# A change to a kernel

A Trainium2 kernel in Tile for eight cores. Each change is traced through the code before it is run; then its result is given, and at the end why.

## The inputs

From the reference program:

~~~python
kernel_name = 'mk_metaformer_d1_conv_nchw96_cbf418'
~~~

The reference program's inputs, by name, type and shape, before any split over the cores:

~~~text
x: bfloat16 [4, 96, 256, 256]
L0_conv_Wv: bfloat16 [96, 96]
L0_conv_bv: bfloat16 [96]
L0_conv_Wqk: bfloat16 [192, 96]
L0_conv_bqk: bfloat16 [192]
L0_conv_Wm1: bfloat16 [2, 256]
L0_conv_bm1: bfloat16 [256]
L0_conv_Wm2: bfloat16 [256, 3]
L0_conv_bm2: bfloat16 [3]
L0_conv_Wdw: bfloat16 [96, 1, 5, 5]
L0_conv_bdw: bfloat16 [96]
L0_conv_Wp: bfloat16 [96, 96]
L0_conv_bp: bfloat16 [96]
L0_ffn_W1: bfloat16 [384, 96]
L0_ffn_b1: bfloat16 [384]
L0_ffn_W2: bfloat16 [96, 384]
L0_ffn_b2: bfloat16 [96]
~~~

## The kernel

This version passes the check below.

~~~python
import numpy as np
import concourse.bass as bass
from concourse import mybir
from concourse.replica_groups import get_cc_xor_peer_info
BF = mybir.dt.bfloat16
F16 = mybir.dt.float16
F32 = mybir.dt.float32
I16 = mybir.dt.int16
ALU = mybir.AluOpType
ACT = mybir.ActivationFunctionType
AX = mybir.AxisListType
C = 96
HID = 384
NB = 16
T = 2048
SCALE = 32.0 ** -0.5
CHUNKS = [(s,) for s in range(16)]
EARLY = {"x", "sqa", "rb", "vc", "q", "k", "vt", "P", "am", "av", "ar", "at", "rf", "rbf", "Rb"}
MAGIC = 1.5 * 2.0 ** 31
def input_shard_spec():
    return {"x": (("core_a", "core_b"), None, None, None)}
def _consts():
    ident = np.eye(128, dtype=np.float32)
    d = -(np.arange(15) - 7).astype(np.float32)
    v = np.sign(d) * np.log1p(np.abs(d))
    rel = np.stack([np.repeat(v, 15), np.tile(v, 15)]).astype(np.float32)
    p = np.arange(128)
    my, mx, w2 = (p % 64) // 8, p % 8, p // 64
    n = np.arange(64)
    ny, nx = n // 8, n % 8
    same_c = ((mx[:, None] < 4) == (nx[None] < 4)) | (w2[:, None] == 0)
    same_r = (my[:, None] < 4) == (ny[None] < 4)
    sel = np.zeros((128, 16, 32), np.float32)
    for j in range(16):
        sel[p, j, 2 * j + w2] = 1.0
    flags = np.zeros((2, 128), np.float32)
    flags[1] = 1.0
    return ident, rel, same_c.astype(np.float32), (~same_r).astype(np.float32), sel, flags
def kernel(tc, ins, outs):
    nc = tc.nc
    out = outs[0]
    x = ins["x"]
    hh = nc.sync.partition_id() % 2
    hh = nc.sync.snap(hh)
    ident_c, rel_c, samec_c, diffr_c, sel_c, flags_c = _consts()
    d_ident = nc.inline_tensor(ident_c, name="c_ident")
    d_rel = nc.inline_tensor(rel_c, name="c_rel")
    d_samec = nc.inline_tensor(samec_c, name="c_samec")
    d_diffr = nc.inline_tensor(diffr_c, name="c_diffr")
    d_sel = nc.inline_tensor(sel_c.reshape(128, 512), name="c_sel")
    d_flags = nc.inline_tensor(flags_c, name="c_flags")
    from contextlib import ExitStack
    es = ExitStack()
    with es:
        cp = es.enter_context(tc.tile_pool(name="consts", bufs=1))
        pp = es.enter_context(tc.tile_pool(name="psum", bufs=1, space=bass.MemoryType.PSUM))
        dp = es.enter_context(tc.tile_pool(name="dram", bufs=1, space=bass.MemoryType.DRAM))
        def W(shape, dt, tag, bufs=1):
            return (wpb if tag in EARLY else pools["late"]).tile(shape, dt, name=tag, tag=tag, bufs=bufs)
        def PS(tag=None, bufs=None, shape=(128, 512), dt=F32):
            n = int(np.prod(shape[1:]))
            v = pp.tile([128, 512 if dt == F32 else 1024], dt, name="bank", tag="bank", bufs=8)[:shape[0], :n]
            if len(shape) == 3:
                v = v.rearrange("p (a b) -> p a b", b=shape[2])
            return v
        ident = cp.tile([128, 128], BF, name="ident")
        idf16 = cp.tile([128, 128], F16, name="idf16")
        sel = cp.tile([128, 16, 32], BF, name="sel")
        flag = cp.tile([128, 1], F32, name="flag")
        nflag = cp.tile([128, 1], F32, name="nflag")
        ones = cp.tile([128, 1], BF, name="ones")
        pools = {}
        wpb = es.enter_context(tc.tile_pool(name="early", bufs=1))
        def load_rows(dst, i0, n):
            xi = x[0]
            if i0 + n <= 126:
                nc.sync.dma_start(dst, xi[:, bass.ds(hh * 128 + (2 + i0), n), :])
            elif i0 >= 126:
                nc.sync.dma_start(dst, xi[:, bass.ds(hh * (-128) + (128 + i0 - 126), n), :])
            else:
                k = 126 - i0
                load_rows(dst[:, 0:k], i0, k)
                load_rows(dst[:, k:n], 126, n - k)
        first_x = {}
        for s_ in range(2):
            first_x[s_] = W([C, T], BF, "x", 3)
            load_rows(first_x[s_][:].rearrange("c (r w) -> c r w", w=256), 2 + 8 * s_, 8)
        stage_pool = tc.tile_pool(name="stage", bufs=1)
        sp = stage_pool.__enter__()
        idst = sp.tile([128, 128], F32, name="idst")
        nc.sync.dma_start(idst[:], d_ident[:, :])
        nc.vector.tensor_copy(ident[:], idst[:])
        nc.vector.tensor_copy(idf16[:], idst[:])
        nc.vector.memset(ones[:], 1.0)
        nc.sync.dma_start(flag[:], d_flags[bass.ds(hh, 1), :].rearrange("a p -> p a"))
        nc.vector.tensor_scalar(nflag[:], flag[:], -1.0, 1.0, op0=ALU.mult, op1=ALU.add)
        wT = {}
        for nm, key, bkey, r0 in (("q", "L0_conv_Wqk", "L0_conv_bqk", 0), ("k", "L0_conv_Wqk", "L0_conv_bqk", 96), ("v", "L0_conv_Wv", "L0_conv_bv", 0)):
            raw = sp.tile([C, C], BF, name="raw" + nm)
            nc.sync.dma_start(raw[:], ins[key][r0:r0 + C, :])
            s = sp.tile([C, 1], F32, name="rs" + nm)
            nc.vector.tensor_reduce(s[:], raw[:], AX.X, ALU.add)
            nc.vector.tensor_scalar(s[:], s[:], -1.0 / C, None, op0=ALU.mult)
            cen = sp.tile([C, C], F16, name="cen" + nm)
            nc.vector.tensor_scalar(cen[:], raw[:], s[:, 0:1], None, op0=ALU.add)
            ps = PS(shape=(C, C))
            nc.tensor.matmul(ps[:], cen[:], idf16[:C, :C], start=True, stop=True)
            w = cp.tile([128, C], F16, name="wT" + nm)
            nc.vector.memset(w[C:128, :], 0.0)
            nc.vector.tensor_copy(w[:C, :], ps[:])
            br = sp.tile([C + 1, C], BF, name="br" + nm)
            nc.sync.dma_start(br[C:C + 1, :], ins[bkey][r0:r0 + C].rearrange("(a o) -> a o", a=1))
            nc.vector.tensor_copy(w[C:C + 1, :], br[C:C + 1, :])
            wT[nm] = w
        rawp = sp.tile([C, C], BF, name="rawp")
        nc.sync.dma_start(rawp[:], ins["L0_conv_Wp"][:, :])
        ps = PS(shape=(C, C))
        nc.tensor.matmul(ps[:], rawp[:], ident[:C, :C], start=True, stop=True)
        wpT = cp.tile([128, C], BF, name="wpT")
        nc.vector.memset(wpT[C:128, :], 0.0)
        nc.vector.tensor_copy(wpT[:C, :], ps[:])
        bdw = sp.tile([C, 1], BF, name="bdw")
        nc.sync.dma_start(bdw[:], ins["L0_conv_bdw"][:].rearrange("(o a) -> o a", a=1))
        bpr = sp.tile([C, 1], BF, name="bpr")
        nc.sync.dma_start(bpr[:], ins["L0_conv_bp"][:].rearrange("(o a) -> o a", a=1))
        ps = PS(shape=(C, 1))
        nc.tensor.matmul(ps[:], wpT[:C, :], bdw[:], start=True, stop=True)
        cvec = cp.tile([C, 1], F32, name="cvec")
        nc.vector.tensor_tensor(cvec[:], ps[:], bpr[:], op=ALU.add)
        def q_mul_tile(dst_f16, src):
            nc.vector.tensor_copy(dst_f16, src)
            nc.vector.tensor_scalar(dst_f16.bitcast(I16), dst_f16.bitcast(I16), MAGIC, MAGIC, op0=ALU.add, op1=ALU.subtract)
        w1T = cp.tile([128, HID], F16, name="w1T")
        nc.vector.memset(w1T[C:128, :], 0.0)
        w2T = cp.tile([128, 3, C], F16, name="w2T")
        for i in range(3):
            r = sp.tile([128, C], BF, name="w1r%d" % i)
            nc.sync.dma_start(r[:], ins["L0_ffn_W1"][i * 128:(i + 1) * 128, :])
            rq = sp.tile([128, C], F16, name="w1q%d" % i)
            q_mul_tile(rq[:], r[:])
            ps = PS(shape=(C, 128), dt=F16)
            nc.tensor.transpose(ps[:], rq[:], idf16[:])
            nc.vector.tensor_copy(w1T[:C, i * 128:(i + 1) * 128], ps[:])
        r = sp.tile([C, HID], BF, name="w2r")
        nc.sync.dma_start(r[:], ins["L0_ffn_W2"][:, :])
        rq = sp.tile([C, HID], F16, name="w2q")
        q_mul_tile(rq[:], r[:])
        for i in range(3):
            ps = PS(shape=(128, C), dt=F16)
            nc.tensor.transpose(ps[:], rq[:, i * 128:(i + 1) * 128], idf16[:C, :C])
            nc.vector.tensor_copy(w2T[:, i, :], ps[:])
        b1 = cp.tile([128, 3], F32, name="b1")
        b2 = cp.tile([C, 1], F32, name="b2")
        b1r = sp.tile([128, 3], BF, name="b1r")
        nc.sync.dma_start(b1r[:], ins["L0_ffn_b1"][:].rearrange("(i p) -> p i", p=128))
        b1h = sp.tile([128, 4], F16, name="b1h")
        nc.vector.tensor_copy(b1h[:, 0:3], b1r[:])
        b2r = sp.tile([C, 1], BF, name="b2r")
        nc.sync.dma_start(b2r[:], ins["L0_ffn_b2"][:].rearrange("(p a) -> p a", a=1))
        nc.vector.tensor_copy(b1h[:C, 3:4], b2r[:])
        nc.vector.tensor_scalar(b1h[:, 0:3].bitcast(I16), b1h[:, 0:3].bitcast(I16), MAGIC, MAGIC, op0=ALU.add, op1=ALU.subtract)
        nc.vector.tensor_scalar(b1h[:C, 3:4].bitcast(I16), b1h[:C, 3:4].bitcast(I16), MAGIC, MAGIC, op0=ALU.add, op1=ALU.subtract)
        nc.vector.tensor_copy(b1[:], b1h[:, 0:3])
        nc.vector.tensor_copy(b2[:], b1h[:C, 3:4])
        relt = sp.tile([2, 225], F32, name="relt")
        nc.sync.dma_start(relt[:], d_rel[:, :])
        wm1r = sp.tile([2, 256], BF, name="wm1r")
        nc.sync.dma_start(wm1r[:], ins["L0_conv_Wm1"][:, :])
        wm1 = sp.tile([2, 256], F32, name="wm1")
        nc.vector.tensor_copy(wm1[:], wm1r[:])
        bm1r = sp.tile([128, 2], BF, name="bm1r")
        nc.sync.dma_start(bm1r[:], ins["L0_conv_bm1"][:].rearrange("(i p) -> p i", p=128))
        bm1 = sp.tile([128, 2], F32, name="bm1")
        nc.vector.tensor_copy(bm1[:], bm1r[:])
        wm2r = sp.tile([128, 2, 3], BF, name="wm2r")
        nc.sync.dma_start(wm2r[:], ins["L0_conv_Wm2"][:, :].rearrange("(i p) h -> p i h", p=128))
        wm2 = sp.tile([128, 2, 3], F16, name="wm2")
        nc.vector.tensor_copy(wm2[:], wm2r[:])
        bm2r = sp.tile([128, 3], BF, name="bm2r")
        nc.sync.dma_start(bm2r[:], ins["L0_conv_bm2"][:].partition_broadcast(128))
        hid = sp.tile([128, 2, 15, 15], F32, name="hid")
        for i in range(2):
            ps = PS(shape=(128, 225))
            nc.tensor.matmul(ps[:], wm1[:, i * 128:(i + 1) * 128], relt[:], start=True, stop=True)
            nc.scalar.activation(hid[:, i].rearrange("p a b -> p (a b)"), ps[:], ACT.Relu, bias=bm1[:, i:i + 1])
        h8 = sp.tile([128, 2, 2, 8, 15, 8], F16, name="h8")
        for b0 in range(8):
            nc.vector.tensor_copy(h8[:, 0, :, b0], hid[:, :, :, b0:b0 + 8])
            nc.vector.tensor_tensor(h8[:, 1, :, b0], hid[:, :, :, b0:b0 + 8], h8[:, 0, :, b0], op=ALU.subtract)
        mc = sp.tile([128, 64], F32, name="mc")
        mr_ = sp.tile([128, 64], F32, name="mr_")
        nc.sync.dma_start(mc[:], d_samec[:, :])
        nc.sync.dma_start(mr_[:], d_diffr[:, :])
        EB = cp.tile([128, 4, 3, 64], BF, name="EB")
        def bias_table():
            psb = PS(shape=(64, 64, 3))
            for n in range(64):
                ny, nx = n // 8, n % 8
                for i in range(4):
                    nc.tensor.matmul(psb[:, n, :], h8[:, i // 2, i % 2, 7 - nx, 7 - ny:15 - ny, :].rearrange("p a b -> p (a b)"), wm2[:, i % 2, :], start=(i == 0), stop=(i == 3))
            bsum = sp.tile([128, 64, 3], F32, name="bsum")
            nc.vector.tensor_tensor(bsum[:64], psb[:], bm2r[:64].unsqueeze(1).to_broadcast([64, 64, 3]), op=ALU.add)
            psb = PS(shape=(128, 64, 3))
            nc.tensor.matmul(psb[64:128].rearrange("p n h -> p (n h)"), idst[:64, :64], bsum[:64].rearrange("p n h -> p (n h)"), start=True, stop=True)
            nc.vector.tensor_copy(bsum[64:128], psb[64:128])
            bh = sp.tile([128, 3, 64], F32, name="bh")
            bt3 = sp.tile([128, 3, 64], F32, name="bt3")
            rowf = sp.tile([128, 64], F32, name="rowf")
            nc.vector.tensor_scalar(rowf[:], mr_[:], flag[:, 0:1], None, op0=ALU.mult)
            nc.vector.tensor_scalar(rowf[:], rowf[:], -1.0, 1.0, op0=ALU.mult, op1=ALU.add)
            nc.vector.tensor_copy(bh[:], bsum[:].rearrange("p n h -> p h n"))
            b3 = [128, 3, 64]
            both = sp.tile([128, 64], F32, name="both")
            nc.vector.tensor_tensor(both[:], mc[:], rowf[:], op=ALU.mult)
            nc.scalar.activation(EB[:, 0].rearrange("p h n -> p (h n)"), bh[:].rearrange("p h n -> p (h n)"), ACT.Exp)
            for i, m_ in ((1, mc), (2, rowf), (3, both)):
                nc.vector.tensor_scalar(m_[:], m_[:], 100.0, -100.0, op0=ALU.mult, op1=ALU.add)
                nc.vector.tensor_tensor(bt3[:], bh[:], m_[:].unsqueeze(1).to_broadcast(b3), op=ALU.add)
                nc.scalar.activation(EB[:, i].rearrange("p h n -> p (h n)"), bt3[:].rearrange("p h n -> p (h n)"), ACT.Exp)
        sels = sp.tile([128, 16, 32], F32, name="sels")
        nc.sync.dma_start(sels[:].rearrange("p a b -> p (a b)"), d_sel[:, :])
        nc.vector.tensor_copy(sel[:], sels[:])
        wdr = sp.tile([C, 5, 5], BF, name="wdr")
        nc.sync.dma_start(wdr[:].rearrange("c a b -> c (a b)"), ins["L0_conv_Wdw"][:, 0, :, :].rearrange("c a b -> c (a b)"))
        Z = [dp.tile([C, 6, 20, 16, 2], BF, name="Zd%d" % i) for i in range(2)]
        def put_z(i, w):
            wi = sp.tile([C, 6, 20, 16, 2], BF, name="wi%d" % i)
            for pq in range(2):
                nc.vector.tensor_copy(wi[:, :, :, :, pq], w[:, pq:pq + 6])
            nc.sync.dma_start(Z[i][:].rearrange("c d r s q -> c (d r s q)"), wi[:].rearrange("c d r s q -> c (d r s q)"))
        wz = sp.tile([C, 7, 20, 16], BF, name="wz")
        wf = wz[:].rearrange("c d r s -> c d (r s)")
        nc.vector.memset(wz[:], 0.0)
        for dx in range(5):
            for dy in range(5):
                d = 5 - dx
                o = 16 * dy
                nc.vector.tensor_copy(wf[:, d, o:o + 15 * 17 + 1:17], wdr[:, dy, dx:dx + 1].to_broadcast([C, 16]))
        put_z(0, wz)
        CW = cp.tile([128, 3, 32, 128], BF, name="CWt")
        def load_cw(zt, r0, r1, g0=0, g1=32):
            for c_ in range(3):
                for par in range(2):
                    p0 = c_ * 40 + par
                    for t in range(3):
                        d = 3 - 2 * (t - 1) - par
                        m0 = c_ * 32
                        src = zt[:, d, r0:r1].rearrange("(g c) r s q -> c r g (s q)", c=3)[c_]
                        nc.sync.dma_start(CW[p0 + 2 * r0:p0 + 2 * r1 - 1:2, t, g0:g1, m0:m0 + 32], src[:, g0:g1])
        def late_taps():
            wl = sp.tile([C, 7, 20, 16], BF, name="wl")
            nc.vector.tensor_copy(wl[:].rearrange("c d r s -> c (d r s)"), wz[:].rearrange("c d r s -> c (d r s)"))
            for (r, s) in ((14, 10), (14, 11), (15, 11), (12, 12), (13, 12), (13, 13)):
                nc.vector.tensor_scalar(wl[:, :, r, s], wl[:, :, r, s], nflag[:C, 0:1], None, op0=ALU.mult)
            wfl = sp.tile([C, 5, 5], F32, name="wfl")
            nc.vector.tensor_scalar(wfl[:], wdr[:], flag[:C, 0:1], None, op0=ALU.mult)
            for (r, s, dy) in ((12, 10, 4), (11, 11, 4), (12, 11, 3), (15, 12, 1), (16, 12, 0), (15, 13, 0)):
                for dx in range(5):
                    d = 5 - dx
                    nc.vector.tensor_tensor(wl[:, d, r, s:s + 1], wl[:, d, r, s:s + 1], wfl[:, dy, dx:dx + 1], op=ALU.add)
            put_z(1, wl)
            stage_pool.__exit__(None, None, None)
            pools["late"] = es.enter_context(tc.tile_pool(name="late", bufs=1, reuse_waits="tile"))
        Vd = dp.tile([C, 132, 2, 130], BF, name="Vd")
        CVd = [dp.tile([C, 16, 2, 128], BF, name="CVd%d" % u) for u in range(8)]
        r1d = [dp.tile([16, 128], F16, name="r1d%d" % s) for s in range(17)]
        r2d = [dp.tile([16, 128], F16, name="r2d%d" % s) for s in range(16)]
        Rd = [dp.tile([C, 64], BF, name="Rd%d" % s) for s in range(16)]
        every = [nc.dram_tensor("every%d" % c, [8, C, len(bs) * T], BF) for c, bs in enumerate(CHUNKS)]
        mhalf = cp.tile([128, 16], F32, name="mhalf")
        nc.vector.memset(mhalf[:], -0.5)
        xs_t = [cp.tile([128, T], F16, name="xs%d" % i) for i in range(2)]
        ao_t = [cp.tile([128, 8, 256], BF, name="ao%d" % i) for i in range(5)]
        cv_t = [cp.tile([128, 8, 2, 128], BF, name="cv%d" % i) for i in range(2)]
        xe = sp.tile([128, 1024], F16, name="xe")
        tt_t = [cp.tile([128, T], F16, name="tt%d" % i) for i in range(2)]
        ci_t = cp.tile([128, 32, 130], BF, name="ci")
        for t_ in xs_t + [xe]:
            nc.gpsimd.memset(t_[C:128, :].bitcast(F32), 0.0)
            nc.gpsimd.memset(t_[C:C + 1, :], 1.0)
        def clear_pads():
            nc.gpsimd.memset(CW[:].rearrange("p a b c -> p (a b c)").bitcast(F32), 0.0)
            nc.gpsimd.memset(ci_t[96:128].rearrange("p a b -> p (a b)").bitcast(F32), 0.0)
            for t_ in ao_t:
                nc.gpsimd.memset(t_[C:128].rearrange("p a b -> p (a b)").bitcast(F32), 0.0)
            for t_ in cv_t:
                nc.gpsimd.memset(t_[C:128].rearrange("p a b c -> p (a b c)").bitcast(F32), 0.0)
            for t_ in tt_t:
                nc.gpsimd.memset(t_[C:128, :].bitcast(F32), 0.0)
        cen = cp.tile([C, C], F16, name="cen")
        nc.vector.tensor_scalar(cen[:], idf16[:C, :C], 1.0 / C, None, op0=ALU.subtract)
        def evac(e, o, i):
            if e == "v":
                nc.vector.tensor_copy(o, i)
            else:
                nc.scalar.activation(o, i, ACT.Copy)
        class Stats:
            def __init__(self, xt, sq, nch, eps, dtile, tag):
                self.__dict__.update(xt=xt, sq=sq, nch=nch, eps=eps, dt=dtile, tag=tag)
            def mm(self):
                self.st = st = PS(shape=(128, 2, self.nch))
                for c in range(self.nch):
                    sl = slice(c * 128, (c + 1) * 128)
                    nc.tensor.matmul(st[:, 0, c:c + 1], self.xt[:, sl], ones[:C, :], start=True, stop=True)
                    nc.tensor.matmul(st[:, 1, c:c + 1], self.sq[:, sl], ones[:C, :], start=True, stop=True)
            def small(self):
                nch, tag, st = self.nch, self.tag, self.st
                m = W([128, 16], F32, tag + "m", 2)
                v = W([128, 16], F32, tag + "v", 2)
                self.rr = rr = W([128, 32], F16, tag + "r", 2)
                nc.vector.tensor_scalar(m[:, :nch], st[:, 0, :], 1.0 / C, None, op0=ALU.mult)
                nc.vector.tensor_tensor(v[:, :nch], m[:, :nch], m[:, :nch], op=ALU.mult)
                nc.vector.scalar_tensor_tensor(v[:, :nch], st[:, 1, :], 1.0 / C, v[:, :nch], op0=ALU.mult, op1=ALU.subtract)
                nc.vector.tensor_scalar(v[:, :nch], v[:, :nch], 0.0, self.eps, op0=ALU.max, op1=ALU.add)
                nc.gpsimd.tensor_tensor(rr[:, :nch], v[:, :nch], mhalf[:, :nch], op=ALU.pow)
            def fin(self):
                k = self.nch
                tp = PS(shape=(32, 128), dt=F16)
                nc.tensor.transpose(tp[:k, :], self.rr[:, :k], idf16[:])
                ts = W([32, 128], F16, self.tag + "t", 2)
                nc.vector.tensor_copy(ts[:k, :], tp[:k, :])
                nc.sync.dma_start(self.dt[0:k, :], ts[:k, :])
        def vtile():
            vc = W([C, 2216], BF, "vc", 1)
            def view(o):
                return vc[:, o:o + 2080].rearrange("c (r q i) -> c r q i", q=2, i=130)
            return vc, view
        def v_store(vc, view, n, dst_rows):
            nc.gpsimd.tensor_copy(view(0)[:, :n, :, 1:3], view(129)[:, :n, :, 0:2])
            v = view(0)
            nc.gpsimd.tensor_copy(v[:, :n, 0, 0:1], v[:, :n, 0, 2:3])
            nc.gpsimd.tensor_copy(v[:, :n, 1, 0:1], v[:, :n, 1, 1:2])
            nc.gpsimd.tensor_copy(v[:, :n, 0, 129:130], v[:, :n, 0, 128:129])
            nc.gpsimd.tensor_copy(v[:, :n, 1, 129:130], v[:, :n, 1, 127:128])
            for (i0, k0, m) in dst_rows:
                nc.gpsimd.dma_start(Vd[:, i0:i0 + m].rearrange("c r q i -> c (r q i)"), vc[:, k0 * 260:(k0 + m) * 260])
        class Ln1:
            def __init__(self, loads, nrows, dtile, xs):
                self.n = nrows * 256
                self.dt, self.xs, self.nrows = dtile, xs, nrows
                if loads[0][1] - 2 in (0, 8):
                    self.xt = first_x[(loads[0][1] - 2) // 8]
                    return
                self.xt = W([C, T], BF, "x", 3)
                xv = self.xt[:, :self.n].rearrange("c (r w) -> c r w", w=256)
                for (k, i0, m) in loads:
                    load_rows(xv[:, k:k + m], i0, m)
            def square(self):
                sq = W([C, T], BF, "sqa", 1)
                nc.gpsimd.tensor_tensor(sq[:, :self.n], self.xt[:, :self.n], self.xt[:, :self.n], op=ALU.mult)
                self.st = Stats(self.xt, sq, self.n // 128, 1e-6, self.dt, "a")
            def fin(self):
                self.st.fin()
                self.rb = rb = W([C, T], F16, "rb", 1) if self.nrows == 8 else sp.tile([C, 1024], F16, name="rbe")
                nch = self.n // 128
                nc.sync.dma_start(rb[:, :self.n], self.dt[0:nch, :].rearrange("a b -> (a b)").partition_broadcast(C))
            def apply(self):
                n = self.n
                x3 = self.xt[:, :n].rearrange("c (r w) -> c r w", w=256)
                r3 = self.rb[:, :n].rearrange("c (r w) -> c r w", w=256)
                o3 = self.xs[:C, :n].rearrange("c (w r x) -> c r w x", w=32, x=8)
                def win(a):
                    return a[:, :, 4:252].rearrange("c r (w x) -> c r w x", x=8)
                nc.vector.tensor_tensor(o3[:, :, 0:31, :], win(x3), win(r3), op=ALU.mult)
                nc.vector.tensor_tensor(o3[:, :, 31, 0:4], x3[:, :, 252:256], r3[:, :, 252:256], op=ALU.mult)
                nc.vector.tensor_tensor(o3[:, :, 31, 4:8], x3[:, :, 0:4], r3[:, :, 0:4], op=ALU.mult)
        class Edge(Ln1):
            def __init__(self):
                Ln1.__init__(self, ((0, 0, 2), (2, 130, 2)), 4, r1d[16], xe)
            def v(self):
                vc, view = vtile()
                for k in range(2):
                    ps = PS(shape=(C, 512))
                    nc.tensor.matmul(ps[:].rearrange("c (r w x) -> c r w x", r=2, x=8), wT["v"][:], self.xs[:, 0:1024].rearrange("c (w r x) -> c r w x", w=32, x=8)[:, 2 * k:2 * k + 2], start=True, stop=True)
                    evac("a", view(3)[:, 2 * k:2 * k + 2, :, 0:128].rearrange("c r q i -> c r i q"), ps[:].rearrange("c (r i q) -> c r i q", r=2, q=2))
                v_store(vc, view, 4, ((0, 0, 2), (130, 2, 2)))
        class Band(Ln1):
            def __init__(self, s):
                self.s = s
                self.qkt = [None, None]
                Ln1.__init__(self, ((0, 2 + 8 * s, 8),), 8, r1d[s], xs_t[s % 2])
            def qk(self, hf):
                qk = self.qkt[hf] = {}
                for nm in ("q", "k"):
                    t_ = W([C, 1024], BF, nm, 2)
                    for e in range(2):
                        ps = PS(shape=(C, 512))
                        nc.tensor.matmul(ps[:], wT[nm][:], self.xs[:, hf * 1024 + e * 512:hf * 1024 + (e + 1) * 512], start=True, stop=True)
                        evac("a", t_[:, e * 512:(e + 1) * 512], ps[:])
                        yield
                    qk[nm] = t_
            def vpoly(self):
                xw = self.xs[:].rearrange("c (w r x) -> c r w x", w=32, x=8)
                vc, view = vtile()
                for k in range(4):
                    ps = PS(shape=(C, 512))
                    nc.tensor.matmul(ps[:].rearrange("c (r w x) -> c r w x", r=2, x=8), wT["v"][:], xw[:, 2 * k:2 * k + 2], start=True, stop=True)
                    evac("a", view(3)[:, 2 * k:2 * k + 2, :, 0:128].rearrange("c r q i -> c r i q"), ps[:].rearrange("c (r i q) -> c r i q", r=2, q=2))
                    yield
                v_store(vc, view, 8, ((2 + 8 * self.s, 0, 8),))
            def vtok(self):
                self.vt = vt = W([128, 16, C], BF, "vt", 2)
                for j0 in range(0, 16, 5):
                    nj = min(5, 16 - j0)
                    ps = PS(shape=(128, 5, C))
                    for j in range(nj):
                        nc.tensor.matmul(ps[:, j, :], self.xs[:, (j0 + j) * 128:(j0 + j + 1) * 128], wT["v"][:], start=True, stop=True)
                    evac("v", vt[:, j0:j0 + nj, :], ps[:, :nj, :])
                    yield
            def scores(self, hf):
                if hf == 0:
                    self.P = W([128, 3, 16, 64], BF, "P", 2)
                P, qk = self.P, self.qkt[hf]
                sps = [PS("s", 3, shape=(128, 8, 64)) for _ in range(3)]
                for j in range(8):
                    if j == 4:
                        yield
                    for w2 in range(2):
                        c0 = (2 * j + w2) * 64
                        for h in range(3):
                            nc.tensor.matmul(sps[h][w2 * 64:(w2 + 1) * 64, j, :], qk["k"][32 * h:32 * h + 32, c0:c0 + 64],
                                             qk["q"][32 * h:32 * h + 32, c0:c0 + 64], start=True, stop=True)
                for h in range(3):
                    nc.scalar.activation(P[:, h, hf * 8:hf * 8 + 8, :], sps[h][:], ACT.Exp, scale=SCALE)
                    e0 = 2 if self.s == NB - 1 else 0
                    nj = 8 if hf == 0 else 7
                    p1 = P[:, h, hf * 8:hf * 8 + nj, :]
                    nc.vector.tensor_tensor(p1, p1, EB[:, e0, h, :].unsqueeze(1).to_broadcast([128, nj, 64]), op=ALU.mult)
                    if hf == 1:
                        p2 = P[:, h, 15, :]
                        nc.vector.tensor_tensor(p2, p2, EB[:, e0 + 1, h, :], op=ALU.mult)
                yield
            def sums(self):
                P, s = self.P, self.s
                Rp = PS("pv", 2, shape=(C, 64))
                for j in range(16):
                    for h in range(3):
                        nc.tensor.matmul(Rp[32 * h:32 * h + 32, :], sel[:, j, :], P[:, h, j, :], start=(j == 0), stop=(j == 15), tile_position=(0, 32 * h))
                rf = W([C, 64], F32, "rf", 2)
                nc.vector.reciprocal(rf[:], Rp[:])
                rbf = W([C, 64], BF, "rbf", 2)
                nc.vector.tensor_copy(rbf[:], rf[:])
                nc.sync.dma_start(Rd[s][:, :], rbf[:])
                self.Rb = Rb = W([C, 32, 64], BF, "Rb", 2)
                nc.sync.dma_start(Rb[:].rearrange("p a b -> p (a b)"), Rd[s][:, :].rearrange("(h w) n -> h (w n)", h=3).unsqueeze(1).to_broadcast([3, 32, T]))
            def pv(self, hf):
                P, vt, Rb = self.P, self.vt, self.Rb
                self.ao = ao_t[self.s % 5]
                ao = self.ao[:C]
                for _ in range(1):
                    u = [PS("pv", 2, shape=(C, 8, 64)) for _ in range(2)]
                    for j in range(8):
                        if j == 4:
                            yield
                        jj = hf * 8 + j
                        for w2 in range(2):
                            for h in range(3):
                                nc.tensor.matmul(u[w2][32 * h:32 * h + 32, j, :], vt[w2 * 64:(w2 + 1) * 64, jj, 32 * h:32 * h + 32],
                                                 P[w2 * 64:(w2 + 1) * 64, h, jj, :], start=True, stop=True, tile_position=(w2 * 64, 32 * h))
                    yield
                    for w2 in range(2):
                        x0 = hf * 128 + w2 * 8 + 4
                        nj = 7 if (hf == 1 and w2 == 1) else 8
                        rb = Rb[:].rearrange("c (a t) n -> c a t n", t=2)[:, hf * 8:hf * 8 + 8, w2, :]
                        uu = u[w2][:]
                        uv = uu.rearrange("c j (r x) -> c j r x", x=8)
                        rv = rb.rearrange("c j (r x) -> c j r x", x=8)
                        ap0 = ao[:, :, x0:x0 + 8]
                        oap = bass.AP(ap0.tensor, ap0.offset, [list(ap0.ap[0]), [16, nj], list(ap0.ap[1]), list(ap0.ap[2])])
                        nc.vector.tensor_tensor(oap, uv[:, 0:nj], rv[:, 0:nj], op=ALU.mult)
                        if nj == 7:
                            u7 = uu[:, 7, :].rearrange("c (r x) -> c r x", x=8)
                            r7 = rb[:, 7, :].rearrange("c (r x) -> c r x", x=8)
                            nc.vector.tensor_tensor(ao[:, :, 252:256], u7[:, :, 0:4], r7[:, :, 0:4], op=ALU.mult)
                            nc.vector.tensor_tensor(ao[:, :, 0:4], u7[:, :, 4:8], r7[:, :, 4:8], op=ALU.mult)
            def proj_load(self):
                s = self.s
                self.cv = cv_t[self.s % 2]
                cv = self.cv[:C]
                u, r0 = s // 2, (s % 2) * 8
                nc.sync.dma_start(cv.rearrange("c r q i -> c (r q i)"), CVd[u][:, r0:r0 + 8].rearrange("c r q i -> c (r q i)"))
            def res_load(self):
                s = self.s
                self.xr = xr = W([C, T], BF, "xr", 2)
                load_rows(xr[:].rearrange("c (r w) -> c r w", w=256), 2 + 8 * s, 8)
            def proj(self):
                ao, cv, xr = self.ao, self.cv, self.xr
                self.x1 = x1 = W([C, T], F16, "x1", 4)
                for k in range(4):
                    ps = PS(shape=(C, 512))
                    nc.tensor.matmul(ps[:], wpT[:], ao[:, 2 * k:2 * k + 2, :].rearrange("c r w -> c (r w)"), start=True, stop=False)
                    nc.tensor.matmul(ps[:].rearrange("c (r i q) -> c r i q", r=2, q=2), wpT[:], cv[:, 2 * k:2 * k + 2].rearrange("c r q i -> c r i q"), start=False, stop=True)
                    sl = slice(k * 512, (k + 1) * 512)
                    nc.vector.scalar_tensor_tensor(x1[:, sl], ps[:], cvec[:, 0:1], xr[:, sl], op0=ALU.add, op1=ALU.add)
                    yield
                sq = W([C, T], BF, "sqb", 2)
                nc.gpsimd.tensor_tensor(sq[:], x1[:], x1[:], op=ALU.mult)
                self.st2 = Stats(x1, sq, 16, 1e-5, r2d[self.s], "b")
            def fin2(self):
                self.st2.fin()
                self.rm = rm = W([C, T], F16, "rm", 2)
                nc.sync.dma_start(rm[:], r2d[self.s][:, :].rearrange("a b -> (a b)").partition_broadcast(C))
            def ln2(self):
                x1, rm = self.x1, self.rm
                self.tt = tt_t[self.s % 2]
                tt = self.tt[:C]
                for k in range(4):
                    sl = slice(k * 512, (k + 1) * 512)
                    ps = PS(shape=(C, 512))
                    nc.tensor.matmul(ps[:], cen[:], x1[:, sl], start=True, stop=True)
                    nc.vector.tensor_tensor(tt[:, sl], ps[:], rm[:, sl], op=ALU.mult)
                    yield
                nc.vector.tensor_scalar(tt.bitcast(I16), tt.bitcast(I16), MAGIC, MAGIC, op0=ALU.add, op1=ALU.subtract)
                self.y = [None, None]
            def ffn1(self, k):
                self.y[k] = y = W([128, 3, 1024], F16, "y", 2)
                for i in range(3):
                    for e in range(2):
                        sl = slice(k * 1024 + e * 512, k * 1024 + (e + 1) * 512)
                        ps = PS(shape=(128, 512))
                        nc.tensor.matmul(ps[:], w1T[:, i * 128:(i + 1) * 128], self.tt[:, sl], start=True, stop=True)
                        evac("a", y[:, i, e * 512:(e + 1) * 512], ps[:])
                        yield
                    nc.vector.tensor_scalar(y[:, i], y[:, i], b1[:, i:i + 1], 0.0, op0=ALU.add, op1=ALU.max)
                    nc.vector.tensor_scalar(y[:, i].bitcast(I16), y[:, i].bitcast(I16), MAGIC, MAGIC, op0=ALU.add, op1=ALU.subtract)
            def ffn2(self, k):
                if k == 0:
                    self.z = W([C, T], F16, "z", 1)
                y, z, x1 = self.y[k], self.z, self.x1
                for e in range(2):
                    ps = PS(shape=(C, 512))
                    for i in range(3):
                        nc.tensor.matmul(ps[:], w2T[:, i, :], y[:, i, e * 512:(e + 1) * 512], start=(i == 0), stop=(i == 2))
                    evac("a", z[:, k * 1024 + e * 512:k * 1024 + (e + 1) * 512], ps[:])
                    yield
                if k == 1:
                    nc.vector.tensor_scalar(z[:], z[:], b2[:, 0:1], None, op0=ALU.add)
                    ob = x1[:].bitcast(BF)
                    nc.gpsimd.tensor_tensor(ob, x1[:], z[:], op=ALU.add)
                    nc.gpsimd.dma_start(out[0, :, 4 + 8 * self.s:12 + 8 * self.s, :].rearrange("c r w -> c (r w)"), ob)
        cvs = {}
        def conv_load(u):
            for c_ in range(3):
                src = Vd[:, 16 * u:16 * u + 20].rearrange("(g c) r q i -> c (r q) g i", c=3)[c_]
                nc.sync.dma_start(ci_t[c_ * 40:c_ * 40 + 40, :, :], src)
        def conv(u, g0, g1):
            if g0 == 0:
                cvs[u] = W([C, 32, 128], BF, "co", 1)
            co = cvs[u]
            for g4 in range(g0, g1):
                ps = PS(shape=(128, 4, 128))
                for gg in range(4):
                    g = g4 * 4 + gg
                    for t in range(3):
                        nc.tensor.matmul(ps[:, gg, :], CW[:, t, g, :], ci_t[:, g, t:t + 128], start=(t == 0), stop=(t == 2))
                    if gg == 1:
                        yield
                evac("a", co[:, g4 * 4:g4 * 4 + 4, :], ps[:C])
                yield
            if g1 == 8:
                for c_ in range(3):
                    dst = CVd[u][:].rearrange("(g c) r q i -> c (r q) g i", c=3)[c_]
                    nc.sync.dma_start(dst, co[c_ * 32:c_ * 32 + 32, :, :])
        bands = {}
        def B(s):
            return bands.get(s)
        def run(*gens):
            gens = [g for g in gens if g is not None]
            while gens:
                for g in list(gens):
                    try:
                        next(g)
                    except StopIteration:
                        gens.remove(g)
        def proj_step(p):
            return 16 if p in (12, 13) else 17 if p > 13 else p + 4
        def ffn_step(p):
            return proj_step(p) + 1
        def conv_parts(t):
            if t == 16:
                return [(7, 0, 8)]
            u, odd = (t - 2) // 2, t % 2
            return [(u, 4 * odd, 4 * odd + 4)] if 0 <= u < 7 else []
        def step(t):
            b0, b1_, b2_ = B(t), B(t + 1), B(t + 2)
            bps = [bands[p] for p in range(NB) if proj_step(p) == t]
            bfs = [bands[p] for p in range(NB) if ffn_step(p) == t]
            more, bfs = bfs[1:], bfs[:1]
            nbs = [bands[p] for p in range(NB) if proj_step(p) == t + 1]
            pieces = [(u, g, g + 1) for (u, g0, g1) in conv_parts(t) for g in range(g0, g1)]
            per = len(pieces) // 4
            def cv(k):
                return seq(*[conv(*a) for a in pieces[per * k:per * (k + 1)]])
            def seq(*gens):
                for g in gens:
                    if g is not None:
                        yield from g
            def of(b, f, *a):
                return getattr(b, f)(*a) if b else None
            def each(bs, f, *a):
                return seq(*[getattr(b, f)(*a) for b in bs])
            if 0 <= t + 3 < NB and not B(t + 3):
                bands[t + 3] = Band(t + 3)
            if b2_:
                b2_.st.mm()
                b2_.st.small()
            run(of(b1_, "qk", 0), cv(0))
            hook(t, 0)
            run(of(b1_, "vpoly"), each(bps, "proj"))
            for b in nbs:
                b.res_load()
            if b2_:
                b2_.fin()
            run(of(b1_, "scores", 0), each(bfs, "ln2"))
            hook(t, 1)
            run(of(b1_, "qk", 1), of(b1_, "vtok"), cv(1))
            run(each(bfs, "ffn1", 0), seq(cv(2), cv(3)))
            if t % 2 and 0 <= t - 1 <= 14:
                conv_load((t - 1) // 2)
            if t in (14, 15):
                load_cw(Z[1], 11, 17, 16 * (t % 2), 16 * (t % 2) + 16)
            for b in bps:
                b.st2.mm()
            hook(t, 2)
            run(of(b1_, "scores", 1), of(b0, "pv", 0))
            for b in bps:
                b.st2.small()
            run(each(bfs, "ffn1", 1), of(b0, "pv", 1))
            if b2_:
                b2_.apply()
            if B(t + 3):
                B(t + 3).square()
            hook(t, 3)
            run(each(bfs, "ffn2", 0))
            for b in nbs:
                b.proj_load()
            if b1_:
                b1_.sums()
            run(each(bfs, "ffn2", 1))
            for b in more:
                run(b.ln2())
                run(b.ffn1(0))
                run(b.ffn1(1))
                run(b.ffn2(0))
                run(b.ffn2(1))
            for b in bps:
                b.fin2()
        def store(c, r):
            n, r0 = len(CHUNKS[c]) * 8, 132 * (r % 2) + 4 * (1 - r % 2) + 8 * CHUNKS[c][0]
            m = min(n, 256 - r0)
            for (a, k0, k1) in ((r0, 0, m), (0, m, n)):
                if k1 > k0:
                    nc.gpsimd.dma_start(out[r // 2, :, a:a + k1 - k0, :].rearrange("c r w -> c (r w)"), every[c][r][:, k0 * 256:k1 * 256])
        entered = []
        def comm(sends, recvs, piece):
            if not sends and not recvs:
                return
            for arm in tc.SwitchCoreId([mybir.EngineType.Pool], n=128):
                r = arm.logical % 8
                if r == 0:
                    if not entered:
                        cc.wait_entry_barrier(synchronizes=[every[0][:, :, :]])
                    for c in recvs:
                        if piece == 0:
                            cc.wait_inc(cc.sems[c], 80, acquire=[every[c][:, :, :]])
                        for r_ in range(2 * piece, 2 * piece + 2):
                            if r_:
                                store(c, r_)
                for c in sends:
                    if r:
                        p = get_cc_xor_peer_info(arm.logical, r)
                        cc.remote_dma(every[c][r], bands[c].x1[:].bitcast(BF), remote_sem=cc.sems[c], pid=p.peer_pid,
                                      routing_id=p.peer_routing_id, dma_engine_mask=p.peer_dma_mask)
            entered.append(1)
        def hook(t, piece):
            sends = [p for p in range(NB) if ffn_step(p) + 1 == t] if piece == 0 else []
            recvs = [p for p in range(NB) if ffn_step(p) + 2 == t]
            comm(sends, recvs, piece)
        with tc.collective(replica_groups=[list(range(8))], sems=len(CHUNKS), shared_outs=[e[:, :, :] for e in every]) as cc:
            with tc.manual_schedule(engines={mybir.EngineType.PE, mybir.EngineType.Activation, mybir.EngineType.DVE, mybir.EngineType.Pool, mybir.EngineType.SP}):
                for t in range(-3, NB + 3):
                    step(t)
                    if t == -3:
                        bands[1] = Band(1)
                    if t == -2:
                        bias_table()
                        ed = Edge()
                        clear_pads()
                        load_cw(Z[0], 0, 20)
                        ed.square()
                    if t == -1:
                        ed.st.mm()
                        ed.st.small()
                        ed.fin()
                    if t == 0:
                        ed.apply()
                        ed.v()
                        late_taps()
                for t in (NB + 3, NB + 4):
                    for k in range(4):
                        hook(t, k)
~~~

## The check

Each version is built for the chip and then run in the instruction-level simulator with its race detector on. The run must end, and the outputs must be finite and agree with the reference within bounds. A version can fail by a data race, a semaphore race, a deadlock, NaN or inf, wrong values, a read of memory that it has not written, or a refusal by the build. The simulator fills memory that was never written with NaN and refuses most reads of bytes that still belong to an earlier tile. Tile gives a tile its slot at its first write; tiles of one tag take their slots in the order in which the code first writes them, while other ready work may be reordered; a deadlock over slots is found when the kernel is built.

## Change 1, to the kernel above

~~~diff
--- before.py
+++ after.py
@@ -303,6 +303,8 @@
                     sl = slice(c * 128, (c + 1) * 128)
                     nc.tensor.matmul(st[:, 0, c:c + 1], self.xt[:, sl], ones[:C, :], start=True, stop=True)
                     nc.tensor.matmul(st[:, 1, c:c + 1], self.sq[:, sl], ones[:C, :], start=True, stop=True)
+                    if c % 2:
+                        yield
             def small(self):
                 nch, tag, st = self.nch, self.tag, self.st
                 m = W([128, 16], F32, tag + "m", 2)
@@ -531,6 +533,8 @@
                     ps = PS(shape=(C, 512))
                     for i in range(3):
                         nc.tensor.matmul(ps[:], w2T[:, i, :], y[:, i, e * 512:(e + 1) * 512], start=(i == 0), stop=(i == 2))
+                        if i < 2:
+                            yield
                     evac("a", z[:, k * 1024 + e * 512:k * 1024 + (e + 1) * 512], ps[:])
                     yield
                 if k == 1:
@@ -564,12 +568,14 @@
         bands = {}
         def B(s):
             return bands.get(s)
-        def run(*gens):
+        def run(*gens, bg=None):
             gens = [g for g in gens if g is not None]
             while gens:
                 for g in list(gens):
                     try:
                         next(g)
+                        if bg is not None:
+                            next(bg, None)
                     except StopIteration:
                         gens.remove(g)
         def proj_step(p):
@@ -601,28 +607,30 @@
                 return seq(*[getattr(b, f)(*a) for b in bs])
             if 0 <= t + 3 < NB and not B(t + 3):
                 bands[t + 3] = Band(t + 3)
+            late = [] if t > 17 else [bands[p] for p in range(NB) if ffn_step(p) == t - 1][:1]
+            bg = of(b2_.st, "mm") if b2_ else None
+            run(of(b1_, "qk", 0), cv(0), each(late, "ffn2", 1), bg=bg)
+            run(of(b1_, "vpoly"), each(bps, "proj"), bg=bg)
+            run(bg)
+            hook(t, 0)
             if b2_:
-                b2_.st.mm()
                 b2_.st.small()
-            run(of(b1_, "qk", 0), cv(0))
-            hook(t, 0)
-            run(of(b1_, "vpoly"), each(bps, "proj"))
             for b in nbs:
                 b.res_load()
-            if b2_:
-                b2_.fin()
             run(of(b1_, "scores", 0), each(bfs, "ln2"))
             hook(t, 1)
             run(of(b1_, "qk", 1), of(b1_, "vtok"), cv(1))
-            run(each(bfs, "ffn1", 0), seq(cv(2), cv(3)))
+            if b2_:
+                b2_.fin()
+            bg = seq(*[b.st2.mm() for b in bps])
+            run(each(bfs, "ffn1", 0), seq(cv(2), cv(3)), bg=bg)
             if t % 2 and 0 <= t - 1 <= 14:
                 conv_load((t - 1) // 2)
             if t in (14, 15):
                 load_cw(Z[1], 11, 17, 16 * (t % 2), 16 * (t % 2) + 16)
-            for b in bps:
-                b.st2.mm()
             hook(t, 2)
-            run(of(b1_, "scores", 1), of(b0, "pv", 0))
+            run(of(b1_, "scores", 1), of(b0, "pv", 0), bg=bg)
+            run(bg)
             for b in bps:
                 b.st2.small()
             run(each(bfs, "ffn1", 1), of(b0, "pv", 1))
@@ -636,7 +644,8 @@
                 b.proj_load()
             if b1_:
                 b1_.sums()
-            run(each(bfs, "ffn2", 1))
+            if t > 16:
+                run(each(bfs, "ffn2", 1))
             for b in more:
                 run(b.ln2())
                 run(b.ffn1(0))
@@ -689,7 +698,7 @@
                         load_cw(Z[0], 0, 20)
                         ed.square()
                     if t == -1:
-                        ed.st.mm()
+                        run(ed.st.mm())
                         ed.st.small()
                         ed.fin()
                     if t == 0:
~~~

### Trace

1. The hunks, in order.
- `Stats.mm` becomes a generator yielding after each odd `c`. It touches one PSUM tile of tag `bank` (8 bufs), plus `xt` and `sq`.
- `ffn2` yields inside its three-matmul accumulation group. Each group touches one `bank` tile, `y` and `z`; `ffn2(1)` also touches `x1`.
- `run` gains `bg`, advanced once per foreground trip.
- `step`: `ffn2(1)` is deferred into the next step through `late`. Both `mm` calls become background work. `hook(t, 0)` moves after `each(bps, "proj")`. `b2_.fin()` moves after `qk 1`.
- The in-step `ffn2(1)` runs only for `t > 16`.
- The edge call becomes `run(ed.st.mm())`.

2. `Stats.mm`: does any caller drop the generator?
- The callers are `of(b2_.st, "mm")`, finished by `run(bg)`; `seq(*[b.st2.mm() for b in bps])`, finished by `run(bg)`; and `run(ed.st.mm())`.
- `self.st` is set at the first `next`, and each `small()` follows a full drain. With `nch=16` there are 8 yields, and with 4 (edge) there are 2.
- When `b2_` is None, `bg` is None and `run(None)` filters it out.
- The `st2` background is a fresh `seq` and is drained before `b.st2.small()`. Closed.

3. PSUM contents under interleaving: can a foreign `start=True` clear the bits of an open group?
- The Trainium skill's PSUM page says a first matmul clears bits over its whole 2 KiB bank, on the quadrants it writes.
- `ffn2` opens `ps` at `i == 0` and yields after `i` of 0 and 1. Foreign matmuls in between go to other `PS()` tiles, each `[128, 512]` F32, which is one full bank.
- In `mm`, every column is a single start/stop matmul, and clearing bits leaves data intact. No group is cut.

4. PSUM slots: is there a ninth live bank?
- First run of a middle step, t=8: `st` of band 10, one `qk` tile, one conv tile and one `ffn2` tile, with the previous `qk`, conv and `ffn2` tiles perhaps still awaiting evacuation. That is 7 at most before a wait on Activation, and those evacuations stand earlier in its order.
- Last run with `bg`: `scores 1` has 3, `pv 0` has 2, `st2` has 1, for a total of 6.
- One bank is held long while the others turn over. With slots taken from a free pool this advances.

5. Deferred `ffn2(1)`: is every band finished exactly once, before its send?
- `proj_step` is p+4 for p up to 11, 16 for p=12 and 13, and 17 for p=14 and 15. `ffn_step` is one more.
- Band 0 has ffn step 5, and `late` at t=6 takes it. Its send is at `hook(6, 0)`, after the first run.
- Band 11 has ffn step 16. The in-step call is skipped because 16 is not above 16, and `late` at t=17 takes it.
- At t=17, band 12 runs in step, and band 13 runs in `more`.
- At t=18, bands 14 and 15 run there, and `late` is `[]`.
- Each band runs `ffn2(1)` once, and `ob` is written ahead of `cc.remote_dma`.

6. Tags touched by that delay.
- `z` (1 buf) is next written by `ffn2(0)`, later in the following step than the `late` add.
- `y` (2 bufs): `ffn1(0)` takes the slot of the old `y[0]`, read in the earlier step. `ffn1(1)` takes the slot of the old `y[1]`, read in `late`. Both reads precede.
- `rb` (1 buf): `fin` now follows `qk 1`, and `apply` still follows it in the same step.

7. `sqa` (1 buf) around the edge.
- At t=-2, `B(1).square()` is followed by `ed.square()`, which waits on Pool for band 1's `mm` in step -1.
- That `mm` is on PE among `qk 0` and `vpoly` of band 0. `qk 0` needs `xs` from DVE, and the first `vc` has no earlier holder. Nothing there needs Pool past `ed.square()`.
- `B(2).square()` then waits for `run(ed.st.mm())`, whose preceding PE work does not need that square. No cycle here.

8. `x1` (4 bufs) against the moved hook: does `proj` ask for a slot that only the later hook frees?
- `proj` does `self.x1 = x1 = W([C, T], F16, "x1", 4)`. The first write is the DVE `scalar_tensor_tensor(x1[:, sl], ...)`. It ends with Pool's `nc.gpsimd.tensor_tensor(sq[:], x1[:], x1[:], op=ALU.mult)`.
- The last reader of an old `x1` is `cc.remote_dma(every[c][r], bands[c].x1[:].bitcast(BF), ...)`, in `hook(t, 0)` on Pool, at `ffn_step(p) + 1`.
- First proj step, t=4: band 0 only. Trivial.
- Middle, t=10: band 6 starts. Live are band 5 (ffn at 10) and band 4 (sent at `hook(10, 0)`). Band 2, whose slot is needed, was sent at t=8. Closed.
- t=16: bands 12 and 13 start, while 11 and 10 are live. That is four tiles; band 9 was sent at t=15. This fits exactly.

9. t=17: `bps` is bands 14 and 15.
- Live at entry are band 11 (sent at `ffn_step(11)+1 = 17`) and bands 12 and 13, whose ffn is in this very step. Band 10 went at `hook(16, 0)`.
- Band 14 takes band 10's slot. Band 15 needs a fifth tile, and the only one that could be freed early is band 11's.
- Band 11's release needs the send in `hook(17, 0)`. Before the change that hook stood ahead of `run(of(b1_, "vpoly"), each(bps, "proj"))`. Now it stands after it.

10. Can Pool reach the send anyway?
- `manual_schedule` names Pool, DVE and PE, so their instructions keep the code's order.
- Pool's order in step 17 is: band 11's `ob` add and store, the square for band 14's `sqb`, the square for band 15's `sqb`, then the `hook(17, 0)` arms.
- Band 15's square reads x1(15). That tile's first DVE write waits for band 11's slot, whose release waits for the send behind this square on the same queue.
- Bands 12 and 13 cannot free a slot instead: their `ln2` and residual add come later in step 17, behind band 15's `proj` on DVE and PE, and their sends are at t=18.
- The cycle is closed on every schedule.

11. Remaining places.
- `small` after `hook(t, 0)` puts Pool's `pow` behind the sends and stores, which only delays it.
- No engine or operand form is new, and no tile grows.

12. Weighing. The PSUM groups, the deferred `ffn2(1)` and the background drains hold. Five `x1` tiles are needed at t=17 from four slots, because band 11's send now follows band 15's square in Pool order. This is independent of timing, and a slot cycle of this kind is found while the kernel is built. The forecast is a deadlock over the `x1` slots, before any values are computed.

Verdict before the run: it deadlocks (chance of passing: 4 in 100).

### Result

The version deadlocked.

~~~text
concourse.bass_interp.DeadlockException: Deadlock detected!
Tile x1_12938 (needed by I-12942, InstTensorScalarPtr from kernel.py::496) is waiting for a slot of tag 'x1' (without tag= or offset=, a tile's tag is its name) of pool 'late' (bufs=4); all of that tag's slots are held by x1_11755, x1_12360, x1_12379, x1_12919.
If the tiles on a line above must be live at the same time, raise bufs= for their tag or give some of them another tag.
Core 0, ins I-12946, InstTensorScalarPtr from kernel.py::496 deadlocked waiting for instruction I-12942, InstTensorScalarPtr from kernel.py::496 to start in instruction I-12946
Core 0, ins I-12950, InstTensorScalarPtr from kernel.py::496 deadlocked waiting for instruction I-12946, InstTensorScalarPtr from kernel.py::496 to start in instruction I-12950
Core 0, ins I-12956, InstTensorTensor from kernel.py::499 deadlocked waiting for instruction I-12946, InstTensorScalarPtr from kernel.py::496 to complete in instruction I-12956
Core 0, ins I-12956, InstTensorTensor from kernel.py::499 deadlocked waiting for instruction I-12950, InstTensorScalarPtr from kernel.py::496 to complete in instruction I-12956
Core 0, ins I-12957, BassTileSwitchBlock from kernel.py::667 deadlocked waiting for instruction I-12956, InstTensorTensor from kernel.py::499 to start in instruction I-12957
Core 0, ins I-13104, InstTensorTensor from kernel.py::513 deadlocked waiting for instruction I-12954, InstTensorScalarPtr from kernel.py::496 to start in instruction I-13104
Core 0, ins I
~~~

## Trying a fix

Trace steps 9 and 10 found this fault. Tile x1_12938, wanted by I-12942, is band 15's; likely the four holders are bands 11 to 14. Square I-12956 holds back I-12957, likely the `hook(17, 0)` switch. That send must precede `proj`, yet follow the deferred `ffn2`.

~~~diff
--- before.py
+++ after.py
@@ -611,7 +611,7 @@
             bg = of(b2_.st, "mm") if b2_ else None
             run(of(b1_, "qk", 0), cv(0), each(late, "ffn2", 1), bg=bg)
+            hook(t, 0)
             run(of(b1_, "vpoly"), each(bps, "proj"), bg=bg)
             run(bg)
-            hook(t, 0)
             if b2_:
                 b2_.st.small()
~~~

The first run still finishes band 11's deferred `ffn2(1)`, so its send follows `ob` and now stands ahead of both squares of step 17. Band 15 then gets band 11's slot, and four `x1` tiles suffice. The statistics bank stays open across the hook, which touches no PSUM and leaves at most seven banks held. A hidden fault in the background matmuls remains possible, but the deferred work was recounted without a cycle. Chance of passing: 88 in 100.

The patched version passed the check.

The run confirms that the early `hook(t, 0)` breaks the cycle with four `x1` tiles; the patched version was not run on a chip. It cures the fault but gives up the change's later hook. "That send must precede `proj`" is too wide: only band 15's square decides. "At most seven banks held" is false: four `qk`, one conv, two `ffn2` tiles and `st` make eight.

## Why change 1 failed

An ordered queue may not hold the release of a slot behind work that needs the tile waiting for that slot. The rule comes from the code's order under `manual_schedule`, and the message shows it at work. Before the change, the early place of `hook(t, 0)`, ahead of the projection run, protected these lines: band 11 was sent before band 15's square stood on Pool.

On a chip. The build stops while the instructions are being ordered, so no program exists and nothing reaches a chip.

The trace in hindsight. The forecast was right, by the right cause. Steps 8 to 10 decided it: step 8 counts exactly four tiles at t=16, step 9 finds the fifth at t=17, and step 10 closes the loop through Pool's order. Two counts in the trace are false, and neither touches the verdict. In step 2 the edge has 4 rows of 256 columns, so `self.n // 128` gives `nch=8` and `mm` yields 4 times, not `nch=4` with 2 yields; `run(ed.st.mm())` drains it either way. In step 4 seven banks is not a maximum: the first run at t=8 asks for four `qk` tiles, one conv tile, two `ffn2` tiles and `st`, so all eight can be open while Activation lags, and the order of the evacuations with slots taken from a free pool, not the count, supports that step's conclusion. The failing run stops at build, so it does not itself test the PSUM contents of step 3; the patched version keeps the changes of steps 3 to 7 and passed, which tests them together and none alone. No second fault showed.

To carry over. When a send moves later on an ordered queue, count, at each step that takes new tiles of its source's tag, those tiles and the ones still unsent against `bufs`, and check whether the send now stands behind work that needs the next slot.
